# A change to a kernel

A Trainium2 kernel in raw Bass. Each change is traced through the code before it is run; then its result is given, and at the end why.

## The inputs

From the reference program:

~~~python
kernel_name = 'mk_lm_tower_d1_tok_ids768_r4_3e7bb3'
~~~

The reference program's inputs, by name, type and shape:

~~~text
x: int32 [64, 128]
fside_BSS_adj_cooc: float32 [64, 128, 128]
itok_BS_1_30519: int32 [64, 128]
fside_BSS_adj_het: float32 [64, 128, 128]
itok_BS_0_30521: int32 [64, 128]
fside_BSS_adj_isg: float32 [64, 128, 128]
itok_BS_1_30520: int32 [64, 128]
L0_tok_word_emb: float32 [30522, 192]
L0_tok_pos_emb: float32 [128, 192]
L0_tok_W_cooc: float32 [16, 192]
L0_tok_b_cooc: float32 [16]
L0_tok_W_het: float32 [16, 192]
L0_tok_b_het: float32 [16]
L0_tok_W_isg: float32 [16, 192]
L0_tok_b_isg: float32 [16]
L0_tok_W_proj: float32 [192, 240]
L0_tok_b_proj: float32 [192]
L0_tok_ln_gamma: float32 [192]
L0_tok_ln_beta: float32 [192]
L0_attn_w1: float32 [16, 3]
L0_attn_b1: float32 [16]
L0_attn_w2: float32 [16, 16]
L0_attn_b2: float32 [16]
L0_attn_w3: float32 [192, 16]
L0_attn_b3: float32 [192]
L0_attn_freq: float32 [16]
L0_attn_deltas_abs: float32 [192]
L0_attn_bias: float32 [192]
L0_ffn_Wr: float32 [8, 192]
L0_ffn_Wi: float32 [8, 768, 192]
L0_ffn_bi: float32 [8, 768]
L0_ffn_Wo: float32 [8, 192, 768]
L0_ffn_bo: float32 [8, 192]
~~~

## The kernel

This version passes the check below. Parts that the changes do not touch are left out, as marked.

~~~python
from contextlib import ExitStack
import concourse.bass as bass
from concourse import mybir
B, S, D = 64, 128, 192
V = 30522
GRAPHS, GD = 3, 16
E, F = 8, 768
D0 = 128
D1 = D - D0
PG = D1 + GRAPHS * GD
Q = 4
NQ = B // Q
FC = F // 128
WI, WO = 2 * F, FC * D
WE = WI + WO
UP, DOWN = WI + FC, WO + D
BLOB = UP + DOWN
XROW = 2 * D + 4
TS = 256
NT = (2 * B * S + E * (TS - 1)) // TS
NC = NT * TS // 128
CC = 8
NCH = D // CC
RING = 4
KG = GRAPHS * Q
QG = 4
GRP = QG * Q
NG = NQ // QG
XR = D // D1
HC = D // 2
PIECES = ((0, 8), (8, 24), (32, 32))
GROUPS = ((0, 32), (32, 32))
HALF = B // 2
W3 = 3
WB = 2
ROUNDS = -(-NT // WB)
FIRST = 3
AHEAD = 5
RX = 6
RY = 4
TG = 16
TB = B // TG
PICKS = 2 * TB
ID_0 = float((127 + 7 - B) * S)
NFFT = 2 * S
EPS_TOK, EPS_LN = 1e-12, 1e-5
TWO_PI = 6.283185307179586
# ... lines 48 to 50 left out
MAGIC = 12582912.0
SPARE = 2 * TS
LATE = 8
def tower(nc, t, out):
    fp32, bf16, i32, u32 = mybir.dt.float32, mybir.dt.bfloat16, mybir.dt.int32, mybir.dt.uint32
    ALU, ACT, AX = mybir.AluOpType, mybir.ActivationFunctionType, mybir.AxisListType
    ctx = ExitStack()
    with ctx:
        def sb(name, shape, dt=fp32):
            return ctx.enter_context(nc.sbuf_tensor(name, shape, dt))
        def sem(name):
            return ctx.enter_context(nc.semaphore(name))
        def repeat(ap, at, n):
            dims = [list(d) for d in ap.ap]
            dims.insert(at, [0, n])
            return bass.AP(tensor=ap.tensor, offset=ap.offset, ap=dims)
        def reverse(ap):
            dims = [list(d) for d in ap.ap]
            step, n = dims[-1]
            dims[-1] = [-step, n]
            return bass.AP(tensor=ap.tensor, offset=ap.offset + step * (n - 1), ap=dims)
        def after(eng, semaphore, value):
            if not isinstance(value, int) or value > 0:
                eng.wait_ge(semaphore, value)
        def steps(eng, n, body, first=1, last=0):
            for it in range(first):
                body(it)
            with eng.Fori(first, n - last) as it:
                body(it)
            for it in range(n - last, n):
                body(it)
        out_rows = out[0:B * S, :].rearrange("(b s) d -> b s d", s=S)
        kpad_d = nc.dram_tensor("kpad_d", (D, NFFT), fp32).ap()
        xtab_d = nc.dram_tensor("xtab_d", (B * S, XROW // 2), fp32).ap()
        blob_d = nc.dram_tensor("blob_d", (E, 128, BLOB), fp32).ap()
        def parts(room):
            up_w, down_w = room[:, 0:UP], room[:, UP:BLOB]
            return (up_w[:, 0:WI // 2].bitcast(bf16), up_w[:, WI // 2:WI].bitcast(bf16), up_w[:, WI:UP],
                    down_w[:, 0:WO // 2].bitcast(bf16), down_w[:, WO // 2:WO].bitcast(bf16), down_w[:, WO:DOWN])
        ident = sb("ident", [128, 128])
        identb = sb("identb", [128, 128], bf16)
        tri = sb("tri", [128, 128], bf16)
        ones_b = sb("ones_b", [128, 128], bf16)
        zero_f = sb("zero_f", [128, 2, D])
        iota_f = sb("iota_f", [128, 256])
        iota_r = sb("iota_r", [128, NC, 2], bf16)
        cst = sb("cst", [128, 128 + 128 + 256 + 128 + 1 + NC + 2 * TG])
        powers = cst[:, 641 + NC:641 + NC + 2 * TG].rearrange("p (k g) -> p k g", k=2)
        mean_w = sb("mean_w", [128, Q])
        cs = sb("cs", [128, 2, KG])
        ids_i = sb("ids_i", [128, 1 + GRAPHS, B], i32)
        wp0 = sb("wp0", [128, D])
        wp1 = sb("wp1", [PG, D])
        posb = sb("posb", [128, D])
        scale_shift = sb("scale_shift", [128, 2 * D])
        gamma, beta = scale_shift[:, 0:D], scale_shift[:, D:2 * D]
        wg = sb("wg", [128, 2, GRAPHS, 128])
        gbias = sb("gbias", [128, 1])
        wr = sb("wr", [128, XR, 128])
        onesf = sb("onesf", [128, E])
        junk = sb("junk", [128, 1])
        filt = sb("filt", [128, 2, 4])
        net = sb("net", [16, 16 + D + 3 + 16 + S])
        w2T, w3T, net_cols = net[:, 0:16], net[:, 16:16 + D], net[:, 16 + D:19 + D]
        w1T, net_z = net[0:3, 19 + D:35 + D], net[0:3, 35 + D:35 + D + S]
        kT = sb("kT", [128, 2, NFFT])
        emb_g = sb("emb_g", [128, 2, Q, D])
        ev_g = sb("ev_g", [128, 2, GRAPHS, Q, D])
        adj_s = sb("adj_s", [128, 2, GRAPHS, Q, 128])
        gt_s = sb("gt_s", [128, 2, KG])
        xt0 = sb("xt0", [128, 2, Q * 128])
        xt1 = sb("xt1", [128, 2, Q * 128])
        ys = sb("ys", [128, 2, Q, D])
        stats = sb("stats", [128, GRP, 6])
        mv = sb("mv", [128, GRP, 2])
        rs = sb("rs", [128, 3, HALF])
        ln1 = sb("ln1", [128, Q])
        ln2 = sb("ln2", [128, 2, 2, Q])
        ln3 = sb("ln3", [128, 2, B])
        Hs = sb("Hs", [128, B, D])
        start = Hs[:, B - 8:B, :].rearrange("p b d -> p (b d)")
        share_w = Hs[:, B - 9, 0:128]
        pos, bproj = start[:, 0:D], start[:, D:2 * D]
        posT0, posT1 = start[:, 2 * D:2 * D + 128], start[0:D1, 2 * D + 128:2 * D + 256]
        dec = start[:, 2 * D + 256:2 * D + 512].rearrange("p (c t) -> p c t", c=2)
        sinb = start[0:16, 2 * D + 512:2 * D + 1152].rearrange("p (n t) -> p n t", n=5)
        U_room = sb("U", [128, max(D * B, B * XROW // 2)])
        U = U_room[:, 0:D * B]
        Ut = U.rearrange("p (c b) -> p c b", b=B)
# ... lines 140 to 151 left out
        wsm = sb("wsm", [128, 4, B])
        rt = ev_g[:, :, :, :, :].rearrange("p a g q d -> p (a g q d)")
        toep = rt[:, 0:RING * CC * 128].rearrange("p (a c t) -> p a c t", a=RING, c=CC)
        at = [0]
        def carve(n):
            at[0] += n
            assert at[0] <= 2 * GRAPHS * Q * D
            return rt[:, at[0] - n:at[0]]
        oh = carve(2 * E * B).rearrange("p (k b e) -> p k b e", k=2, e=E)
# ... lines 161 to 163 left out
        def of_group(room, g):
            first, n = GROUPS[g]
            return room[:, E * first:E * (first + n)].rearrange("p (e b) -> p e b", e=E)
        cnt = carve(4 * E).rearrange("p (a e) -> p a e", a=4)
        slot = carve(2 * B)
# ... lines 169 to 186 left out
        def sums(i):
            return bank[5 + i // 2][:, (i % 2) * NC:(i % 2 + 1) * NC]
# ... lines 189 to 191 left out
        def carve_h(n):
            at_h[0] += n
            assert at_h[0] <= D * B
            return flat[:, at_h[0] - n:at_h[0]]
# ... lines 196 to 203 left out
        bank = [ctx.enter_context(nc.psum_tensor(f"bank{i}", [128, 512], fp32)) for i in range(8)]
# ... lines 205 to 209 left out
        filt_arg = sem("filt_arg")
        kpad_stored = sem("kpad_stored")
        kready = sem("kready")
        dec_done = sem("dec_done")
        pos_done = sem("pos_done")
        pos_t = sem("pos_t")
        pos_ts = sem("pos_ts")
        adj_in = [sem(f"adj_in{p}") for p in range(2)]
        emb_in = [sem(f"emb_in{p}") for p in range(2)]
        ev_in = [[sem(f"ev_in{p}{j}") for j in range(GRAPHS)] for p in range(2)]
        pool_turn = sem("pool_turn")
        sp_turn = sem("sp_turn")
        summed = sem("summed")
        colsum = sem("colsum")
        cs_ready = sem("cs_ready")
        emb_t = sem("emb_t")
        xt_ready = sem("xt_ready")
        gvec = sem("gvec")
        gt_ready = sem("gt_ready")
        gfeat = sem("gfeat")
        gfeat_ready = sem("gfeat_ready")
        proj = sem("proj")
        proj_read = sem("proj_read")
        ln_ready = sem("ln_ready")
        rows_done = sem("rows_done")
        moments_done = sem("moments_done")
        w_in = sem("w_in")
        w_hi = sem("w_hi")
        w_lo = sem("w_lo")
        w_out = sem("w_out")
        toep_in = [sem(f"toep_in{s}") for s in range(RING)]
        turned = sem("turned")
        conv = sem("conv")
        conv_read = sem("conv_read")
        rest_done = sem("rest_done")
        ln_done = sem("ln_done")
        xrow_out = sem("xrow_out")
# ... lines 247 to 284 left out
        N_LOADS = 17
        def landed_by(q):
            return 16 * (q // 2 + 1)
        def store_expert(eng, e):
            eng.wait_ge(w_lo, e + 1)
            eng.dma_start(blob_d[bass.ds(e, 1), :, :].rearrange("e p x -> p (e x)"), blob[:, :]).then_inc(w_out, 16)
        @block.sync
        def _(sp):
            n = [0]
            def load(dst, src):
                n[0] += 1
                sp.dma_start(dst, src).then_inc(loaded, 16)
            sp.dma_start(ids_i[:, :, :], t["ids"].rearrange("p (j b) -> p j b", j=1 + GRAPHS)).then_inc(ids_in, 16)
            load(cst[:, :], t["cst"])
            load(wp0[:, :], t["WpT"][0:D0, :])
            load(wp1[:, :], t["WpT"][D0:D0 + PG, :])
            load(pos[:, :], t["pos"])
            load(bproj[:, :], t["b_proj"].partition_broadcast(128))
            load(scale_shift[:, :], t["gamma_beta"].partition_broadcast(128))
            pitch = 2 * GRAPHS * 128
            for c, first, rows in ((0, 0, D0), (1, 128 - D1, D1)):
                own = bass.AP(tensor=wg, offset=first * pitch + c * GRAPHS * 128 + D1,
                              ap=[[pitch, rows], [128 + GD, GRAPHS], [1, GD]])
                load(own, t["WgT"][c * D0:c * D0 + rows, :].rearrange("d (j g) -> d j g", j=GRAPHS))
            load(gbias[D1:PG, :], t["gbias"])
            for h in range(2):
                e = slice(h * E, (h + 1) * E)
                load(wr[:, h, e], t["WrT"][0:D0, :])
                load(wr[h * D1:(h + 1) * D1, 2, e], t["WrT"][D0:D, :])
            load(filt[:, 0, 0:3], t["filt"][0:D0, :])
            load(filt[0:D1, 1, 0:3], t["filt"][D0:D, :])
            load(net[:, 0:19 + D], t["net"])
            load(net[0:3, 19 + D:35 + D + S], t["net_in"])
            assert n[0] == N_LOADS, n[0]
            def load_adj(i, p):
                for j in range(GRAPHS):
                    sp.dma_start(adj_s[:, p, j, :, :].rearrange("p r h -> p (r h)"),
                                 t["adj"][j][bass.ds(i * Q, Q), :, :].rearrange("b (c r) h -> (b c) (r h)", r=Q)).then_inc(adj_in[p], 16)
            def load_expert(e):
                sp.dma_start(wst[:, :], t["wsrc"][bass.ds(e, 1), :, :].rearrange("e p x -> p (e x)")).then_inc(w_in, 16)
                bi, bo = parts(blob)[2], parts(blob)[5]
                sp.dma_start(bi, t["bi"][bass.ds(e, 1), :, :].rearrange("e p x -> p (e x)")).then_inc(w_in, 16)
                sp.dma_start(bo,
                              t["bo"][bass.ds(e, 1), :, :].rearrange("e o x -> o (e x)").to_broadcast([128, D])).then_inc(w_in, 16)
            load_adj(0, 0)
            load_adj(1, 1)
            load_expert(0)
            with sp.Fori(0, NQ // 2 - 1) as it:
                for p in range(2):
                    sp.wait_ge(colsum, 2 * it + p + 1)
                    load_adj(2 * it + p + 2, p)
                sp.wait_ge(w_out, 16 * (it + 1))
                sp.sem_inc(sp_turn, 1)
                load_expert(it + 1)
            sp.wait_ge(kready, 2)
            sp.dma_start(kpad_d[0:D0, :], kT[:, 0, :]).then_inc(kpad_stored, 16)
            sp.dma_start(kpad_d[D0:D, :], kT[0:D1, 1, :]).then_inc(kpad_stored, 16)
            sp.wait_ge(kpad_stored, 32)
            def load_toep(c, s):
                src = bass.AP(tensor=kpad_d.tensor, offset=c * (CC * NFFT), ap=[[1, 128], [NFFT, CC], [1, 128]])
                sp.dma_start(toep[:, s, :, :], src).then_inc(toep_in[s], 16)
            sp.wait_ge(gvec, NQ)
            for s in range(RING):
                load_toep(s, s)
            store_expert(sp, E - 1)
            with sp.Fori(1, NCH // RING) as it:
                for s in range(RING):
                    sp.wait_ge(turned, it * RING + s + 1 - RING)
                    load_toep(it * RING + s, s)
            def store_rows(g):
                sp.dma_start(out_rows[bass.ds(g * GRP, GRP), :, :].rearrange("b s d -> s b d"),
                             Hs[:, bass.ds(g * GRP, GRP), :]).then_inc(h_out, 16)
            def store_inputs(g):
                sp.wait_ge(wts_done, g // 2 + 1)
                sp.sem_inc(sp_turn, 1)
                sp.wait_ge(ln_done, QG * (g + 1))
                sp.sem_inc(sp_turn, 1)
                sp.dma_start(xtab_d[bass.ds(g * (GRP * S), GRP * S), :].rearrange("(b s) x -> s b x", s=S),
                             xrow_f[:, bass.ds(g * GRP, GRP), :]).then_inc(xrow_out, 16)
            sp.wait_ge(cast_done, 1)
# ... lines 365 to 374 left out
            def expert(q):
                return sp.value_load(eid[0:1, bass.ds(q, 1)], min_val=0, max_val=E - 1)
            def load_up(e, w):
                sp.dma_start(wbuf[w][:, 0:UP], blob_d[bass.ds(e, 1), :, 0:UP].rearrange("e p x -> p (e x)")).then_inc(wi_in[w], 16)
            def load_down(e, w):
                sp.dma_start(wbuf[w][:, UP:BLOB], blob_d[bass.ds(e, 1), :, UP:BLOB].rearrange("e p x -> p (e x)")).then_inc(wo_in[w], 16)
# ... lines 381 to 383 left out
            def reload_up(q, w):
                e, held = expert(q), expert(q - WB)
                sp.wait_ge(gelu, FC // 2 * (q - WB + 1))
                sp.sem_inc(sp_turn, 1)
                with sp.If(e != held):
                    load_up(e, w)
                with sp.Else():
                    sp.sem_inc(wi_in[w], 16)
            def reload_down(q, w):
                e, held = expert(q), expert(q - WB)
                sp.wait_ge(biased, q - WB + 1)
                sp.sem_inc(sp_turn, 1)
                with sp.If(e != held):
                    load_down(e, w)
                with sp.Else():
                    sp.sem_inc(wo_in[w], 16)
            def reload(it):
                for w in range(WB):
                    q = WB * it + w
                    if isinstance(q, int) and q >= NT:
                        break
                    reload_up(q, w)
                    if not (isinstance(q, int) and q == WB):
                        reload_down(q - 1, 1 - w)
            reload(1)
            with sp.Fori(2, ROUNDS - 1) as it:
                reload(it)
            reload(ROUNDS - 1)
            reload_down(NT - 1, (NT - 1) % WB)
            sp.wait_ge(h_out, 16 * (NG + 1))
            for h in range(2):
                for a in range(2):
                    sp.wait_ge(scat[h][a], landed_by(NT - 1 - (NT - 1 - a) % 2))
        @block.gpsimd
        def _(pool):
            def gathers(i):
                p = i % 2
                if i > 0:
                    pool.wait_ge(ev_in[1 - p][0], 16 * Q * ((i - 1) // 2 + 1))
                after(pool, emb_t, i - 1)
                for b in range(Q):
                    pool.indirect_dma_start(emb_g[:, p, b, :], None, t["word_emb"],
                                            bass.IndirectOffsetOnAxis(ap=ids_i[:, 0, i * Q + b:i * Q + b + 1], axis=0)).then_inc(emb_in[p], 16)
                after(pool, gvec, i - 1)
                for j in range(GRAPHS):
                    if j == 2:
                        pool.wait_ge(emb_in[p], 16 * Q * (i // 2 + 1))
                    elif i > 0:
                        pool.wait_ge(ev_in[1 - p][j + 1], 16 * Q * ((i - 1) // 2 + 1))
                    for b in range(Q):
                        pool.indirect_dma_start(ev_g[:, p, j, b, :], None, t["word_emb"],
                                                bass.IndirectOffsetOnAxis(ap=ids_i[:, 1 + j, i * Q + b:i * Q + b + 1], axis=0)).then_inc(ev_in[p][j], 16)
            pool.wait_ge(ids_in, 16)
            for i in range(NQ):
                gathers(i)
            for c in range(D0 // CC, NCH):
                k = c * CC - D0
                pool.wait_ge(conv_read, c + 1)
                nc.gpsimd.tensor_copy(rest_h[:, :, k:k + CC], Hs[:, :, c * CC:(c + 1) * CC]).then_inc(rest_done, 1)
            def fetch(q):
                after(pool, hid, q - RX + 1)
                for h in range(2):
                    pool.indirect_dma_start(xg_f[:, q % RX, h, :], None, xtab_d,
                                            bass.IndirectOffsetOnAxis(ap=id_g[:, 2 * q + h:2 * q + h + 1], axis=0)).then_inc(xg_in[q % RX], 16)
            def add_rows(q):
                before = held[q] if q in held else landed_by(q - 1)
                for h in range(2):
                    if q > 1:
                        pool.wait_ge(scat[h][q % 2], landed_by(q - 2))
                    if q > 0:
                        pool.wait_ge(scat[h][(q - 1) % 2], before)
                        pool.sem_inc(pool_turn, 1)
                pool.wait_ge(yo_ready, q + 1)
                for h in range(2):
                    pool.indirect_dma_start(out, bass.IndirectOffsetOnAxis(ap=id_s[:, 2 * q + h:2 * q + h + 1], axis=0), yo[:, q % RY, h, :], None,
                                            compute_op=ALU.add).then_inc(scat[h][q % 2], 16)
            pool.wait_ge(xrow_out, 16 * NG)
            pool.wait_ge(w_out, 16 * E)
            pool.wait_ge(ids_done, 1)
            for q in range(FIRST):
                fetch(q)
            held = {NT - LATE + k: pool.value_load(late[0:1, k:k + 1], min_val=landed_by(NT - LATE - 3), max_val=landed_by(NT - 2)) for k in range(LATE)}
            pool.wait_ge(h_out, 16 * (NG + 1))
            fetched = FIRST
            for q in range(NT):
                while fetched < min(NT, q + FIRST + 1 + min(q // 2, AHEAD - FIRST)):
                    fetch(fetched)
                    fetched += 1
# ... lines 472 to 476 left out
        def _(pe):
            mm = nc.tensor.matmul
            pe.wait_ge(loaded, 16 * N_LOADS)
            mm(bank[7][0:16, 0:128], w1T, net_z, start=True, stop=True).then_inc(filt_step, 1)
            nc.tensor.transpose(bank[1][:, 0:128], pos[:, 0:D0], cst[:, 0:128])
            nc.tensor.transpose(bank[1][0:D1, 128:256], pos[:, D0:D], cst[:, 0:128]).then_inc(pos_t, 1)
            pe.wait_ge(pos_ts, 1)
            mm(bank[2][:, 0:D], posT0[:, :], wp0[:, :], start=True, stop=False)
            mm(bank[2][:, 0:D], posT1[:, :], wp1[0:D1, :], start=False, stop=True).then_inc(pos_t, 1)
            pe.wait_ge(cast_done, 1)
            for r in range(XR):
# ... lines 488 to 490 left out
            def filter_layer(n):
                pe.wait_ge(filt_in, n)
                if n == 1:
                    mm(bank[7][0:16, 128:256], w2T, sinb[:, 3, :], start=True, stop=True).then_inc(filt_step, 1)
                else:
                    mm(bank[7][:, 256:384], w3T[:, 0:D0], sinb[:, 4, :], start=True, stop=True)
                    mm(bank[7][0:D1, 384:512], w3T[:, D0:D], sinb[:, 4, :], start=True, stop=True).then_inc(filt_step, 1)
                    pe.wait_ge(kready, 2)
            def column_means(i, p):
                pe.wait_ge(summed, i + 1)
                after(pe, cs_ready, i)
                for j in range(GRAPHS):
                    k = p * KG + j * Q
                    last = mm(bank[0][:, k:k + Q], adj_s[:, p, j, 0, :], mean_w[:, :], start=True, stop=True)
                last.then_inc(colsum, 1)
            def turn_embeddings(it, i, p):
                after(pe, xt_ready, i)
                pe.wait_ge(emb_in[p], 16 * Q * (it + 1))
                for b in range(Q):
                    nc.tensor.transpose(bank[1][:, b * 128:(b + 1) * 128], emb_g[:, p, b, 0:D0], ident[:, :])
                    last = nc.tensor.transpose(bank[2][0:D1, b * 128:(b + 1) * 128], emb_g[:, p, b, D0:D], ident[:, :])
                last.then_inc(emb_t, 1)
            def graph_vectors(it, i, p):
                pe.wait_ge(cs_ready, i + 1)
                after(pe, gfeat_ready, i)
                for j in range(GRAPHS):
                    pe.wait_ge(ev_in[p][j], 16 * Q * (it + 1))
                    for b in range(Q):
                        k = j * Q + b
                        mm(bank[3][:, k:k + 1], ev_g[:, p, j, b, 0:D0], cs[:, p, k:k + 1], start=True, stop=True)
                        last = mm(bank[3][:, 16 + k:17 + k], ev_g[:, p, j, b, D - 128:D], cs[:, p, k:k + 1], start=True, stop=True)
                last.then_inc(gvec, 1)
            def graph_features(i):
                pe.wait_ge(gt_ready, i + 1)
                for j in range(GRAPHS):
                    for c in range(2):
                        last = mm(bank[3][:, 256:256 + Q], wg[:, c, j, :], gt_s[:, c, j * Q:(j + 1) * Q],
                                  start=j == 0 and c == 0, stop=j == GRAPHS - 1 and c == 1)
                last.then_inc(gfeat, 1)
            def project(i, p):
                after(pe, proj_read, i - 1)
                pe.wait_ge(gfeat_ready, i + 1)
                for b in range(Q):
                    ps = bank[4 + 2 * p + b // 2][:, (b % 2) * D:(b % 2 + 1) * D]
                    mm(ps, xt0[:, p, b * 128:(b + 1) * 128], wp0[:, :], start=True, stop=False)
                    last = mm(ps, xt1[0:PG, p, b * 128:(b + 1) * 128], wp1[:, :], start=False, stop=True)
                last.then_inc(proj, 1)
            def pair(it):
                for p in range(2):
                    i = 2 * it + p
                    opening = isinstance(it, int) and it == 0
                    turn_embeddings(it, i, p)
                    if not (isinstance(i, int) and i == NQ - 1):
                        column_means(i + 1, 1 - p)
                    graph_vectors(it, i, p)
                    graph_features(i)
                    if opening and p == 1:
                        filter_layer(2)
                    project(i, p)
                    if opening and p == 0:
                        filter_layer(1)
            column_means(0, 0)
            steps(pe, NQ // 2, pair, last=1)
            pe.wait_ge(rows_done, NQ)
            def chunk(it, s):
                c = it * RING + s
                pe.wait_ge(turned, c + 1)
                for k in range(CC):
                    n = 2 if k < CC - 1 else 1
                    last = mm(bank[6 + s % 2][:, k * B:(k + n) * B], tp[:, s % 2, k, :],
                              Ut[:, bass.ds(c * CC + k, n), :].rearrange("p c b -> p (c b)"), start=True, stop=True)
                last.then_inc(conv, 1)
            for s in range(RING):
                if s >= 2:
# ... lines 565 to 570 left out
            def turn_quad(i):
                if i == 0:
                    pe.wait_ge(conv_read, NCH)
                after(pe, xnT_ready, i - 1)
                to = (bank[1], bank[2]) if i % 2 == 0 else (bank[5], bank[6])
                for h in range(Q // 2):
                    b = i * Q + 2 * h
                    if i == 0 and h == 0:
                        pe.wait_ge(rest_done, NCH - D0 // CC)
                    for c, part in enumerate((Hs[:, b, 0:D0], Hs[:, b + 1, 0:D0], rest_h[:, b:b + 2, :].rearrange("p b d -> p (b d)"))):
                        c += XR * h
                        last = nc.tensor.transpose(to[c // 4][:, c % 4 * 128:c % 4 * 128 + 128], part, ident[:, :])
                last.then_inc(xn_t, 1)
            def score(i):
                p = i % 2
                g = next(k for k, (first, n) in enumerate(GROUPS) if i * Q < first + n)
                pe.wait_ge(xnT_ready, i + 1)
                after(pe, chosen, g - 1)
                for h in range(Q // 2):
                    at_h = (i * Q - GROUPS[g][0] + 2 * h) * E
                    for r in range(XR):
                        last = mm(bank[3 + g % 2][:, at_h:at_h + 128], xnT[:, p, XR * h + r, :], wr[:, r, :], start=r == 0, stop=r == XR - 1)
                last.then_inc(logits, 1)
            def rank(g):
                pe.wait_ge(hot_ready, g + 1)
                first, n = GROUPS[g]
                place = bank[7][:, E * first:E * (first + n)]
                by_row = lambda ap: ap.rearrange("p e b -> p b e")
                mm(place, tri[:, :], by_row(of_group(ohb, g)), start=True, stop=False)
                last = mm(place, ones_b[:, :], by_row(of_group(cum, g)), start=False, stop=g == 0)
                for k in range(g):
                    ends = of_group(cum, k)[:, :, GROUPS[k][1] - 1]
                    last = mm(place, ones_b[:, :], repeat(ends, 1, n), start=False, stop=k == g - 1)
                last = mm(bank[0][:, 0:E], ones_b[:, :], of_group(cum, g)[:, :, n - 1], start=g == 0, stop=g == len(GROUPS) - 1)
                last.then_inc(ranks, 1)
            pe.wait_ge(router_ready, 1)
            turn_quad(0)
            for i in range(NQ):
                if i + 1 < NQ:
                    turn_quad(i + 1)
                score(i)
# ... lines 612 to 617 left out
            for x in (5, 6):
                mm(bank[x][:, 0:2 * NC], zero_b, ramp, start=True, stop=False)
            for g in range(TG):
                pe.wait_ge(hot_p_ready, g + 1)
# ... lines 622 to 628 left out
            def idle_passes(n):
                for _ in range(n):
                    mm(bank[2][:, 0:128], zero_b, identb[:, :], start=True, stop=True)
            idle_passes(45)
            pe.wait_ge(ids_done, 1)
            idle_passes(40)
            xT_ps = bank[0][:, :].bitcast(bf16)
            def turn_rows(q):
                pe.wait_ge(x_lo, q + 1)
                for h in range(2):
                    for c in range(3):
                        last = nc.tensor.transpose(xT_ps[:, c * TS + h * 128:c * TS + h * 128 + 128],
                                                   xs[:, q % 2, h, c * 128:(c + 1) * 128], identb[:, :])
                last.then_inc(xg_t, 1)
            def up_tile(q):
# ... lines 644 to 648 left out
                for f in range(FC):
                    if f % 2 == 0:
                        after(pe, gelu, FC // 2 * (q - 1) + f // 2 + 1)
                    ps = bank[2 + f // 2][:, (f % 2) * TS:(f % 2 + 1) * TS]
                    a = slice(f * 128, (f + 1) * 128)
                    r = slice(F + f * 128, F + (f + 1) * 128)
                    mm(ps, hi[:, a], x0, start=True, stop=False)
                    mm(ps, hi[:, a], x2, start=False, stop=False)
                    mm(ps, lo[:, a], x0, start=False, stop=False)
                    mm(ps, hi[:, r], x1, start=False, stop=False)
                    last = mm(ps, lo[:, r], x1, start=False, stop=True)
                    if f % 2:
                        last.then_inc(up, 1)
            def down_tile(q):
# ... lines 663 to 665 left out
                pe.wait_ge(hid, q + 1)
                after(pe, biased, q - W3 + 1)
                for h in range(2):
                    ps = bank[5 + w][:, h * D:(h + 1) * D]
                    for f in range(FC):
                        c = slice(f * D, (f + 1) * D)
                        n = slice(h * 128, (h + 1) * 128)
                        mm(ps, hh[w][:, f, n], hi[:, c], start=f == 0, stop=False)
                        mm(ps, hh[w][:, f, n], lo[:, c], start=False, stop=False)
# ... lines 675 to 685 left out
        def _(act):
            f = nc.scalar.activation
            act.wait_ge(pos_t, 1)
            f(posT0[:, :], bank[1][:, 0:128], ACT.Copy)
            f(posT1[:, :], bank[1][0:D1, 128:256], ACT.Copy).then_inc(pos_ts, 1)
            def filter_sine(n):
                act.wait_ge(filt_arg, n + 1)
                f(sinb[:, 3 + n, :], sinb[:, 2, :], ACT.Sin).then_inc(filt_in, 1)
            def filter_decay():
                trow = cst[:, 512:640]
                f(dec[:, 0, :], trow, ACT.Exp, scale=filt[:, 0, 3:4])
                f(dec[0:D1, 1, :], trow[0:D1, :], ACT.Exp, scale=filt[0:D1, 1, 3:4]).then_inc(dec_done, 1)
            filter_sine(0)
            act.wait_ge(cast_done, 1)
            act.wait_ge(loaded, 16 * N_LOADS)
            def column_copy(i, p):
                act.wait_ge(colsum, i + 1)
                after(act, gvec, i - 1)
                f(cs[:, p, :], bank[0][:, p * KG:(p + 1) * KG], ACT.Copy).then_inc(cs_ready, 1)
            def embedding_copy(i, p):
                act.wait_ge(emb_t, i + 1)
                after(act, proj, i - 1)
                f(xt0[:, p, :], bank[1][:, :], ACT.Copy)
                f(xt1[0:D1, p, :], bank[2][0:D1, :], ACT.Copy).then_inc(xt_ready, 1)
            def graphs(i, p):
                act.wait_ge(gvec, i + 1)
                f(gt_s[:, 0, :], bank[3][:, 0:KG], ACT.Copy)
                f(gt_s[:, 1, :], bank[3][:, 16:16 + KG], ACT.Copy).then_inc(gt_ready, 1)
                act.wait_ge(gfeat, i + 1)
                f(xt1[D1:PG, p, :].rearrange("p (b s) -> p b s", b=Q), repeat(bank[3][D1:PG, 256:256 + Q], 2, 128), ACT.Relu,
                  bias=gbias[D1:PG, :]).then_inc(gfeat_ready, 1)
            def normal(i, p):
                act.wait_ge(ln_ready, i + 1)
                for b in range(Q):
                    last = f(Ut[:, :, bass.ds(i * Q + b, 1)].rearrange("p c b -> p (c b)"),
                             Hs[:, bass.ds(i * Q + b, 1), :].rearrange("p b d -> p (b d)"), ACT.Identity,
                             scale=ln2[:, p, 0, b:b + 1], bias=ln2[:, p, 1, b:b + 1])
                last.then_inc(rows_done, 1)
            def split_hi(e):
                act.wait_ge(w_in, 48 * (e + 1))
                f(parts(blob)[0], wst[:, 0:WI], ACT.Copy)
                f(parts(blob)[3], wst[:, WI:WE], ACT.Copy).then_inc(w_hi, 1)
            def pairs(it):
                for p in range(2):
                    i = 2 * it + p
                    embedding_copy(i, p)
                    if not (isinstance(i, int) and i == NQ - 1):
                        column_copy(i + 1, 1 - p)
                    graphs(i, p)
# ... lines 735 to 741 left out
                if not (isinstance(it, int) and it > 0):
                    store_expert(act, it)
            column_copy(0, 0)
            steps(act, NQ // 2, pairs, last=1)
            def turn(it, s):
                act.wait_ge(toep_in[s], 16 * (it + 1))
                after(act, conv, it * RING + s - 1)
                f(tp[:, s % 2, :, :], reverse(toep[:, s, :, :]), ACT.Copy).then_inc(turned, 1)
            turn(0, 0)
            turn(0, 1)
            normal(NQ - 1, 1)
            for s in range(2, RING):
                turn(0, s)
            with act.Fori(1, NCH // RING) as it:
                for s in range(RING):
                    turn(it, s)
            def seeds(k):
                first, n = PIECES[k]
                b = slice(first, first + n)
                act.wait_ge(var_ready, k + 1)
                f(seed[:, 1, b], seed[:, 0, b], ACT.Sqrt, scale=-2.0).then_inc(seed_ready, 1)
            def turned_for(b):
                return max(0, min(NQ, -(-((b + 1) * XROW // 2 - 72 * B) // (Q * D1))))
            def row_part(b):
                if b % Q == 0:
                    act.wait_ge(moments_done, next(k for k, (first, n) in enumerate(PIECES) if b < first + n) + 1)
                last = f(xrow_f[:, b, 0:D], Hs[:, b, :], ACT.Identity, scale=ln3[:, 0, b:b + 1], bias=ln3[:, 1, b:b + 1])
                if b % Q == Q - 1:
                    last.then_inc(ln_done, 1)
            def turned_parts(i):
                p = i % 2
                src = (bank[1], bank[2]) if p == 0 else (bank[5], bank[6])
                act.wait_ge(xn_t, i + 1)
                after(act, logits, i - 1)
                f(xnT[:, p, 0:4, :], src[0][:, :].rearrange("p (c n) -> p c n", c=4), ACT.Copy)
                f(xnT[:, p, 4:6, :], src[1][:, 0:256].rearrange("p (c n) -> p c n", c=2), ACT.Copy).then_inc(xnT_ready, 1)
            def gap_exp(h):
                act.wait_ge(gap_ready, h + 1)
                b = slice(h * HALF, (h + 1) * HALF)
                f(wsm[:, 1, b], wsm[:, 0, b], ACT.Exp).then_inc(exp_done, 1)
            f(junk[:, :], mean_w[:, 0:1], ACT.Sqrt)
            done = 0
            for i in range(NQ):
                turned_parts(i)
                if i in (0, 5, 12):
                    seeds((0, 5, 12).index(i))
                if i == NQ - 1:
                    gap_exp(0)
                while done < min(3 * (i - 1), 8 + 3 * max(0, i - 6)):
                    assert turned_for(done) <= i + 1
                    row_part(done)
# ... lines 793 to 798 left out
            for g in range(TG):
                act.wait_ge(hot_q_ready, g + 1)
                after(act, pick_used, g - 1)
                for k in range(2):
                    m = slice(k * TB // 2, (k + 1) * TB // 2)
                    last = f(hot_s[:, g % 2, m, :, :], hot_q[:, g % 2, m, :, :], ACT.Copy, scale=powers[:, k, g:g + 1])
                last.then_inc(hot_s_ready, 1)
            def row_hi(q):
                act.wait_ge(xg_in[q % RX], 32 * (q // RX + 1))
                after(act, xg_t, q - 1)
                f(xs[:, q % 2, :, 0:D], xg_f[:, q % RX, :, 0:D], ACT.Copy).then_inc(x_hi, 1)
            row_hi(0)
            act.wait_ge(h_out, 16 * (NG + 1))
            def hidden(q, w):
                bi = parts(wbuf[q % WB])[2]
                for c in range(0, FC, 2):
                    act.wait_ge(up, FC // 2 * q + c // 2 + 1)
                    for d in (c, c + 1):
                        ps = bank[2 + c // 2][:, (d % 2) * TS:(d % 2 + 1) * TS]
                        f(hh[w][:, d, :], ps, ACT.Gelu, bias=bi[:, d:d + 1])
                        last = f(hf[w][:, d, :], ps, ACT.Gelu, bias=bi[:, d:d + 1])
                    last.then_inc(gelu, 1)
            for q in range(NT):
                if q + 1 < NT:
                    row_hi(q + 1)
                after(act, down, q - W3 + 1)
                hidden(q, q % W3)
        @block.vector
        def _(dve):
            v = nc.vector
            fence = dve.drain
            dve.wait_ge(loaded, 16 * N_LOADS)
            v.tensor_copy(ident[:, :], cst[:, 0:128])
            v.tensor_copy(identb[:, :], cst[:, 0:128])
            v.tensor_scalar(tri[:, :], cst[:, 128:256], -1.0, None, ALU.add)
            v.tensor_copy(iota_f[:, :], cst[:, 256:512])
            v.tensor_copy(iota_r[:, :, :], repeat(cst[:, 256:256 + NC], 2, 2))
            v.memset(ones_b[:, :], 1.0)
            v.memset(zero_f[:, :, :], 0.0)
            v.memset(mean_w[:, :], 0.0)
            for h in range(2):
                v.memset(wr[:, h, (1 - h) * E:(2 - h) * E], 0.0)
                v.memset(wr[h * D1:(h + 1) * D1, 2, (1 - h) * E:(2 - h) * E], 0.0)
            v.memset(wr[:, :, 2 * E:128], 0.0)
            v.memset(share_w, 1.0 / D)
            v.memset(onesf[:, :], 1.0)
            v.tensor_scalar(rev_e[:, :], cst[:, 256:256 + E], -1.0, float(E), ALU.mult, ALU.add)
            fence()
            for b in range(Q):
                v.memset(mean_w[b * 128 // Q:(b + 1) * 128 // Q, b:b + 1], 1.0 / 128)
            v.memset(kT[:, :, S:NFFT], 0.0)
            v.memset(wg[0:128 - D1, 1, :, :], 0.0)
            for j in range(GRAPHS):
                for c, first in ((0, 0), (1, 128 - D1)):
                    v.memset(wg[first:128, c, j, 0:D1 + j * GD], 0.0)
                    v.memset(wg[first:128, c, j, D1 + (j + 1) * GD:128], 0.0)
            v.tensor_scalar(filt[:, 0, 3:4], filt[:, 0, 0:1], -1.0, None, ALU.mult)
            v.tensor_scalar(filt[0:D1, 1, 3:4], filt[0:D1, 1, 0:1], -1.0, None, ALU.mult).then_inc(cast_done, 1)
            def filter_argument(n):
                dve.wait_ge(filt_step, n + 1)
                fence()
                v.tensor_scalar(sinb[:, 0, :], bank[7][0:16, n * 128:(n + 1) * 128], net_cols[:, n:n + 1], net_cols[:, 2:3], ALU.add, ALU.mult)
                fence()
                v.tensor_scalar(sinb[:, 1, :], sinb[:, 0, :], 1.0 / TWO_PI, MAGIC, ALU.mult, ALU.add)
                fence()
                v.tensor_scalar(sinb[:, 1, :], sinb[:, 1, :], MAGIC, None, ALU.subtract)
                src = sinb[:, 0, :]
                if n:
                    dve.wait_ge(filt_in, n)
# ... lines 868 to 871 left out
                fence()
                v.tensor_scalar(sinb[:, 2, :], sinb[:, 2, :], 3.1415925, -3.1415925, ALU.min, ALU.max).then_inc(filt_arg, 1)
            def filter_taps():
                dve.wait_ge(filt_step, 3)
                dve.wait_ge(dec_done, 1)
                for c, n in ((0, D0), (1, D1)):
                    kk = kT[0:n, c, 0:S]
                    v.tensor_scalar(kk, bank[7][0:n, 256 + 128 * c:384 + 128 * c], filt[0:n, c, 1:2], 1.0 / NFFT, ALU.add, ALU.mult)
                    fence()
                    v.tensor_tensor(kk, kk, dec[0:n, c, :], ALU.mult)
                    fence()
                    v.tensor_tensor(kT[0:n, c, S - 1:S], kT[0:n, c, S - 1:S], filt[0:n, c, 2:3], ALU.add).then_inc(kready, 1)
# ... lines 884 to 886 left out
            for h in range(2):
                e = slice(h * E, (h + 1) * E)
                half = slice(h * D1, (h + 1) * D1)
                v.tensor_tensor(wr[:, h, e], wr[:, h, e], bank[5][:, e], ALU.subtract)
                last = v.tensor_tensor(wr[half, 2, e], wr[half, 2, e], bank[5][half, e], ALU.subtract)
# ... lines 892 to 908 left out
            def aggregate(n):
                fence()
                for b in range(n):
                    v.bn_aggr(mv[:, b, :], stats[:, b, :])
                fence()
            def moments(n, src):
                for b in range(n):
                    v.bn_stats(stats[:, b, :], src(b))
                aggregate(n)
            def rows(i, p):
                dve.wait_ge(proj, i + 1)
                for h in range(Q // 2):
                    last = v.tensor_tensor(ys[:, p, 2 * h:2 * h + 2, :], bank[4 + 2 * p + h][:, 0:2 * D].rearrange("p (b d) -> p b d", b=2),
                                           repeat(posb[:, :], 1, 2), ALU.add)
                last.then_inc(proj_read, 1)
                fence()
                moments(Q, lambda b: ys[:, p, b, :])
# ... lines 926 to 938 left out
            def split_lo(e):
                dve.wait_ge(w_hi, e + 1)
                hi_up, lo_up, _, hi_down, lo_down, _ = parts(blob)
                v.tensor_tensor(lo_up, wst[:, 0:WI], hi_up, ALU.subtract)
                v.tensor_tensor(lo_down, wst[:, WI:WE], hi_down, ALU.subtract).then_inc(w_lo, 1)
            def row_sums(i, p, turn):
                dve.wait_ge(adj_in[p], 16 * GRAPHS * turn)
                a = adj_s[:, p, :, :, :]
                v.tensor_tensor(a[:, :, 0:2, :], a[:, :, 0:2, :], a[:, :, 2:4, :], ALU.add)
                fence()
                v.tensor_tensor(a[:, :, 0, :], a[:, :, 0, :], a[:, :, 1, :], ALU.add).then_inc(summed, 1)
# ... lines 950 to 952 left out
            def pairs(it):
                if not (isinstance(it, int) and it == NQ // 2 - 1):
                    row_sums(2 * it + 2, 0, it + 2)
                rows(2 * it, 0)
                if isinstance(it, int) and it == 0:
                    filter_argument(1)
                    filter_taps()
                if not (isinstance(it, int) and it > 0):
                    split_lo(it)
                if not (isinstance(it, int) and it == NQ // 2 - 1):
                    row_sums(2 * it + 3, 1, it + 2)
                rows(2 * it + 1, 1)
# ... lines 965 to 970 left out
            def add_conv(it, s):
                c = it * RING + s
                dve.wait_ge(conv, c + 1)
                h = Hs[:, :, bass.ds(c * CC, CC)]
                v.tensor_tensor(h, h, bank[6 + s % 2][:, :].rearrange("p (c b) -> p b c", b=B), ALU.add).then_inc(conv_read, 1)
            fence()
            def block_stats(r, places):
                for b in places:
                    v.bn_stats(hstats[:, b, r, :], Hs[:, b:b + 1, r * D1:(r + 1) * D1].rearrange("p b d -> p (b d)"))
# ... lines 980 to 992 left out
            def variances(k):
                first, n = PIECES[k]
                block_stats(2, range(first, first + n))
                fence()
                for b in range(first, first + n):
                    v.bn_aggr(hmv[:, b, :], hstats[:, b, :, :])
                fence()
                b = slice(first, first + n)
                v.tensor_scalar(seed[:, 0, b], hmv[:, b, 1], EPS_LN, -0.5, ALU.add, ALU.mult).then_inc(var_ready, 1)
# ... lines 1002 to 1015 left out
            def choices(g):
                first, n = GROUPS[g]
                b = slice(first, first + n)
                dve.wait_ge(logits, (first + n) // Q)
                lg = bank[3 + g % 2][:, 0:n * E].rearrange("p (b e) -> p b e", b=n)
                rev = repeat(rev_e[:, :], 1, n)
# ... lines 1022 to 1038 left out
            def hot_sum(g):
                first, n = GROUPS[g]
                b = slice(first, first + n)
                flat_e = lambda ap: ap.rearrange("p e b -> p (e b)")
                v.tensor_tensor(of_group(ohb, g).rearrange("p e b -> p b e"), oh[:, 0, b, :], oh[:, 1, b, :], ALU.add)
                fence()
                v.tensor_tensor_scan(flat_e(of_group(cum, g)), flat_e(seg), flat_e(of_group(ohb, g)), 0.0,
                                     ALU.mult, ALU.add).then_inc(hot_ready, 1)
            def gaps(h):
                b = slice(h * HALF, (h + 1) * HALF)
                v.tensor_tensor(wsm[:, 0, b], wsm[:, 0, b], ln3[:, 0, b], ALU.mult).then_inc(gap_ready, 1)
            def shares(h):
                b = slice(h * HALF, (h + 1) * HALF)
                dve.wait_ge(exp_done, h + 1)
                v.tensor_scalar(wsm[:, 2, b], wsm[:, 1, b], 1.0, None, ALU.add)
                fence()
                v.reciprocal(wsm[:, 3, b], wsm[:, 2, b])
                fence()
                v.tensor_copy(xrow_f[:, b, D], wsm[:, 3, b])
                v.scalar_tensor_tensor(xrow_f[:, b, D + 1], wsm[:, 1, b], 1.0, wsm[:, 3, b], ALU.subtract, ALU.mult).then_inc(wts_done, 1)
# ... lines 1059 to 1099 left out
            def one_hot(out, places, g, width):
                here = places[:, g, :, :].rearrange("p k (m i) -> p (k m) i", i=2)
                return v.tensor_tensor(out, repeat(iota_r[:, 0:width, :], 1, PICKS // 2), repeat(here, 2, width), ALU.is_equal)
            for g in range(TG):
# ... lines 1104 to 1107 left out
                if g == 1:
                    dve.wait_ge(eid_turned, 1)
                    v.tensor_scalar(eid[:, :], bank[1][0:1, 0:NT], float(E - 1), None, ALU.min).then_inc(eid_done, 1)
            raw = bank[1][0:1, :]
            assert (NT - LATE) % 2 == 1
# ... lines 1113 to 1144 left out
            def row_lo(q):
                dve.wait_ge(x_hi, q + 1)
                rows, split = xg_f[:, q % RX, :, :], xs[:, q % 2, :, :]
                v.tensor_tensor(split[:, :, D:D + D1], rows[:, :, D0:D], split[:, :, D0:D], ALU.subtract)
                v.tensor_tensor(split[:, :, D + D1:2 * D], rows[:, :, 0:D0], split[:, :, 0:D0], ALU.subtract).then_inc(x_lo, 1)
            def transposed(q, w):
                dve.wait_ge(xg_t, q + 1)
                v.tensor_copy(xgT[:, w, :, :], bank[0][:, :].bitcast(bf16)[:, 0:3 * TS].rearrange("p (c n) -> p c n", c=3)).then_inc(xgT_ready, 1)
            def weights(q, w):
                for h in range(2):
                    v.scalar_tensor_tensor(wk[:, w, h:h + 1], xg_f[:, q % RX, h, D + 1:D + 2], row_k[:, 2 * q + h:2 * q + h + 1],
                                           xg_f[:, q % RX, h, D:D + 1], ALU.mult, ALU.add)
            def split_hidden(q, w, blocks):
                for c in blocks:
                    dve.wait_ge(gelu, FC // 2 * q + c // 2 + 1)
                    last = v.tensor_tensor(hl[w][:, c:c + 2, :], hf[w][:, c:c + 2, :], hh[w][:, c:c + 2, :], ALU.subtract)
                return last
            def bias_out(q):
                w, x = q % W3, q % RY
                for h in range(2):
                    if q >= RY:
                        dve.wait_ge(scat[h][q % 2], landed_by(q - RY))
                dve.wait_ge(down, q + 1)
                v.tensor_tensor(yo[:, x, :, :], bank[5 + w][:, 0:2 * D].rearrange("p (h d) -> p h d", h=2),
                                repeat(parts(wbuf[q % WB])[5], 1, 2), ALU.add).then_inc(biased, 1)
                fence()
                for h in range(2):
                    last = v.tensor_scalar(yo[:, x, h, :], yo[:, x, h, :], wk[:, w, h:h + 1], None, ALU.mult)
                last.then_inc(yo_ready, 1)
# ... lines 1174 to 1190 left out
def kernel(**inputs):
# ... lines 1192 to 1195 left out
    L = "L0_tok_"
# ... lines 1197 to 1200 left out
    cst = np.concatenate([np.eye(128, dtype=np.float32), (r[:, None] < r[None, :]).astype(np.float32),
                          np.tile(np.arange(256, dtype=np.float32), (128, 1)), np.tile(t[::-1], (128, 1)), r[:, None],
# ... lines 1203 to 1229 left out
    for name, x in arrays.items():
        feeds[f"in_{name}"] = np.ascontiguousarray(x)
        handles[name] = nc.dram_tensor(f"in_{name}", x.shape, mybir.dt.from_np(x.dtype), kind="ExternalInput").ap()
    handles["adj"] = [handles[f"adj{j}"] for j in range(GRAPHS)]
    out = nc.dram_tensor("out_0", (B * S + SPARE, D), mybir.dt.float32, kind="ExternalOutput").ap()
# ... lines 1235 to 1238 left out
~~~

## The check

Each version is built for the chip and then run in the instruction-level simulator with its race detector on. The run must end, and the outputs must be finite and agree with the reference within bounds. A version can fail by a data race, a semaphore race, a deadlock, NaN or inf, wrong values, a read of memory that it has not written, or a refusal by the build. The simulator fills memory that was never written with NaN and refuses most reads of bytes that still belong to an earlier tile.

## Change 1, to the kernel above

~~~diff
--- before.py
+++ after.py
@@ -97,7 +97,8 @@
         cst = sb("cst", [128, 128 + 128 + 256 + 128 + 1 + NC + 2 * TG])
         powers = cst[:, 641 + NC:641 + NC + 2 * TG].rearrange("p (k g) -> p k g", k=2)
         mean_w = sb("mean_w", [128, Q])
-        cs = sb("cs", [128, 2, KG])
+        cs = sb("cs", [128, 2, KG + 32])
+        pick_b = sb("pick_b", [128, Q])
         ids_i = sb("ids_i", [128, 1 + GRAPHS, B], i32)
         wp0 = sb("wp0", [128, D])
         wp1 = sb("wp1", [PG, D])
@@ -118,6 +119,7 @@
         ev_g = sb("ev_g", [128, 2, GRAPHS, Q, D])
         adj_s = sb("adj_s", [128, 2, GRAPHS, Q, 128])
         gt_s = sb("gt_s", [128, 2, KG])
+        gsum = [ev_g[:, p, 0, 0:GRAPHS, :].rearrange("p b d -> p (b d)") for p in range(2)]
         xt0 = sb("xt0", [128, 2, Q * 128])
         xt1 = sb("xt1", [128, 2, Q * 128])
         ys = sb("ys", [128, 2, Q, D])
@@ -225,6 +227,8 @@
         emb_t = sem("emb_t")
         xt_ready = sem("xt_ready")
         gvec = sem("gvec")
+        gsum_ready = sem("gsum_ready")
+        gpick = sem("gpick")
         gt_ready = sem("gt_ready")
         gfeat = sem("gfeat")
         gfeat_ready = sem("gfeat_ready")
@@ -343,7 +347,7 @@
             def load_toep(c, s):
                 src = bass.AP(tensor=kpad_d.tensor, offset=c * (CC * NFFT), ap=[[1, 128], [NFFT, CC], [1, 128]])
                 sp.dma_start(toep[:, s, :, :], src).then_inc(toep_in[s], 16)
-            sp.wait_ge(gvec, NQ)
+            sp.wait_ge(gpick, NQ)
             for s in range(RING):
                 load_toep(s, s)
             store_expert(sp, E - 1)
@@ -424,7 +428,7 @@
                 for b in range(Q):
                     pool.indirect_dma_start(emb_g[:, p, b, :], None, t["word_emb"],
                                             bass.IndirectOffsetOnAxis(ap=ids_i[:, 0, i * Q + b:i * Q + b + 1], axis=0)).then_inc(emb_in[p], 16)
-                after(pool, gvec, i - 1)
+                after(pool, gpick, i - 1)
                 for j in range(GRAPHS):
                     if j == 2:
                         pool.wait_ge(emb_in[p], 16 * Q * (i // 2 + 1))
@@ -515,11 +519,24 @@
                 after(pe, gfeat_ready, i)
                 for j in range(GRAPHS):
                     pe.wait_ge(ev_in[p][j], 16 * Q * (it + 1))
+                    if j == 2:
+                        after(pe, proj_read, i)
+                    n = min(D, 512 - j * D)
                     for b in range(Q):
                         k = j * Q + b
-                        mm(bank[3][:, k:k + 1], ev_g[:, p, j, b, 0:D0], cs[:, p, k:k + 1], start=True, stop=True)
-                        last = mm(bank[3][:, 16 + k:17 + k], ev_g[:, p, j, b, D - 128:D], cs[:, p, k:k + 1], start=True, stop=True)
+                        rows = slice(32 * b, 32 * b + 32)
+                        last = mm(bank[3][rows, j * D:j * D + n], cs[:, p, k:k + 32], ev_g[:, p, j, b, 0:n], start=True, stop=True)
+                for b in range(Q):
+                    k = 2 * Q + b
+                    last = mm(bank[5][32 * b:32 * b + 32, 2 * D:3 * D - n], cs[:, p, k:k + 32], ev_g[:, p, 2, b, n:D], start=True, stop=True)
                 last.then_inc(gvec, 1)
+            def graph_columns(i, p):
+                pe.wait_ge(gsum_ready, i + 1)
+                for j in range(GRAPHS):
+                    for c, first in ((0, 0), (1, D - 128)):
+                        last = mm(bank[3][:, 16 * c + j * Q:16 * c + (j + 1) * Q], gsum[p][:, j * D + first:j * D + first + 128], pick_b[:, :],
+                                  start=True, stop=True)
+                last.then_inc(gpick, 1)
             def graph_features(i):
                 pe.wait_ge(gt_ready, i + 1)
                 for j in range(GRAPHS):
@@ -543,6 +560,7 @@
                     if not (isinstance(i, int) and i == NQ - 1):
                         column_means(i + 1, 1 - p)
                     graph_vectors(it, i, p)
+                    graph_columns(i, p)
                     graph_features(i)
                     if opening and p == 1:
                         filter_layer(2)
@@ -701,7 +719,7 @@
             def column_copy(i, p):
                 act.wait_ge(colsum, i + 1)
                 after(act, gvec, i - 1)
-                f(cs[:, p, :], bank[0][:, p * KG:(p + 1) * KG], ACT.Copy).then_inc(cs_ready, 1)
+                f(cs[:, p, 0:KG], bank[0][:, p * KG:(p + 1) * KG], ACT.Copy).then_inc(cs_ready, 1)
             def embedding_copy(i, p):
                 act.wait_ge(emb_t, i + 1)
                 after(act, proj, i - 1)
@@ -709,6 +727,10 @@
                 f(xt1[0:D1, p, :], bank[2][0:D1, :], ACT.Copy).then_inc(xt_ready, 1)
             def graphs(i, p):
                 act.wait_ge(gvec, i + 1)
+                n = 3 * D - 512
+                f(gsum[p][:, 0:512], bank[3][:, :], ACT.Copy)
+                f(gsum[p][:, 512:3 * D], bank[5][:, 2 * D:2 * D + n], ACT.Copy).then_inc(gsum_ready, 1)
+                act.wait_ge(gpick, i + 1)
                 f(gt_s[:, 0, :], bank[3][:, 0:KG], ACT.Copy)
                 f(gt_s[:, 1, :], bank[3][:, 16:16 + KG], ACT.Copy).then_inc(gt_ready, 1)
                 act.wait_ge(gfeat, i + 1)
@@ -836,6 +858,8 @@
             v.memset(ones_b[:, :], 1.0)
             v.memset(zero_f[:, :, :], 0.0)
             v.memset(mean_w[:, :], 0.0)
+            v.memset(pick_b[:, :], 0.0)
+            v.memset(cs[:, :, :], 0.0)
             for h in range(2):
                 v.memset(wr[:, h, (1 - h) * E:(2 - h) * E], 0.0)
                 v.memset(wr[h * D1:(h + 1) * D1, 2, (1 - h) * E:(2 - h) * E], 0.0)
@@ -846,6 +870,7 @@
             fence()
             for b in range(Q):
                 v.memset(mean_w[b * 128 // Q:(b + 1) * 128 // Q, b:b + 1], 1.0 / 128)
+                v.memset(pick_b[b * 128 // Q:b * 128 // Q + 1, b:b + 1], 1.0)
             v.memset(kT[:, :, S:NFFT], 0.0)
             v.memset(wg[0:128 - D1, 1, :, :], 0.0)
             for j in range(GRAPHS):
~~~

### Trace

1. Hunks in order.
 - `cs` widens from `[128, 2, 12]` to `[128, 2, 44]`; new SBUF tile `pick_b` `[128, 4]`.
 - `gsum[p]` is a 576-column view of `ev_g[:, p, 0, 0:3, :]`.
 - New semaphores `gsum_ready` and `gpick`.
 - SP's wait before the Toeplitz loads moves from `gvec` to `gpick`.
 - Pool's wait before graph gathers moves from `gvec` to `gpick`.
 - `graph_vectors` puts 32-row results in banks 3 and 5, with a wait on `proj_read`; new `graph_columns`, called before `graph_features`.
 - `column_copy` writes only `cs[:, p, 0:KG]`.
 - `graphs` on ACT copies banks 3 and 5 to `gsum`, then waits on `gpick`.
 - DVE sets `pick_b` and zeroes `cs`.

2. Arithmetic of the first product. For graph j and batch b, k = 4j + b, and `cs[:, p, k:k + 32]` is the stationary operand (K=128, M=32). `ev_g[:, p, j, b, 0:n]` streams n columns. Output row 32b + m holds the sum over s of cs[s, k+m]·ev[s, d], so row 32b is the wanted vector. The largest k is 11 and ends at 43, inside 44. Columns 0 to 11 are the real means and 12 to 43 are zeros, so the other 31 rows are finite by-products.

3. Column ranges. n = min(192, 512 − 192j) gives 192, 192, 128, so bank 3 receives 0:192, 192:384 and 384:512. After the loop n is 128, and bank 5 receives `2 * D:3 * D - n` = 384:448, 64 columns from `ev_g[..., 128:192]`. Four values of b cover partitions 0 to 127. ACT reads all of bank 3 and bank 5 columns 384 to 447 (its n is 576 − 512 = 64), all written just before. No output crosses a bank.

4. Do the repeated `start=True` flags damage earlier columns? The Trainium skill's PSUM page says such a matmul clears has-written bits over the bank and the written quadrants, not the data. Each product is one matmul, so nothing accumulates across these groups. `graph_features` accumulates at 256:260 with its own start on the first of six, and no other matmul on the bank falls between them. Values survive.

5. Operand legality: output partitions start at 0, 32, 64, 96 with 32 rows. The tensor engine page allows column tiles at those starts and asks that the tile position follow the output's start partition. K is 128, so one row tile is used throughout; the hazard of different row tiles in a bank does not arise. The second product has K=128, M=128, N=4, all from SBUF.

6. The second product. `pick_b` is 1 at (32b, b) and 0 elsewhere, because b*128//4 is 32b. `gsum[p][:, j*D + first : +128]` with first 0 or 64 ends at most at 384 + 64 + 128 = 576. Output column b is row 32b, features 0:128 or 64:192, the same pair as the old `0:D0` and `D - 128:D`. Destinations 16c + 4j to 16c + 4j + 4 match ACT's reads at 0:12 and 16:28. Zero weights meet only finite rows.

7. Who writes `cs` and `pick_b` first? DVE memsets both before the first `fence()`, writes the ones after that fence, and increments `cast_done` afterwards. PE and ACT each wait on `cast_done` before using `cs`. The ones do not overtake the zeros because of the fence. `column_copy` for i overwrites parity p only after gvec ≥ i − 1, when `graph_vectors(i − 2)` has finished; the other parity is a separate row. The padding stays zero.

8. Does `gsum` overwrite gathers still needed, or get overwritten? ACT writes after gvec ≥ i + 1, which the last bank 5 matmul raises, after PE waited for all three `ev_in[p][j]`. The skill says matmuls complete in program order, so every read of `ev_g[:, p]` is over. For i=0, gathers(2) is next to target p=0, and `after(pool, gpick, 1)` holds it until `graph_columns(0)` has read `gsum[0]`. For i=10, gathers(12) needs gpick 11, that is iteration 10 finished. Gathers(1) writes only p=1. At the end `sp.wait_ge(gpick, NQ)` = 16 protects the `toep` alias of the same bytes. The moved waits are exactly what the reuse needs.

9. Bank 5 against DVE. `project` for p=0 uses bank 5 columns 0:384, and `rows` reads them. Is a PE write at 384:448 able to collide with that read? At j == 2, `after(pe, proj_read, i)` comes before the bank 5 loop. For i=1 it needs proj_read 1, so rows(0) has read; for i=15 it needs 15. For i=0 no wait is emitted, but DVE's earlier use of bank 5 is the `wr` subtraction. PE waits summed ≥ 1 in `column_means(0, 0)`, raised by `row_sums`, whose definition and calls follow that subtraction on DVE, with a fence inside. The printed order closes this, though the calling line itself is left out.

10. Bank 5 and bank 3 against ACT. ACT's two copies run after gvec i + 1; PE's next instruction is the wait on `gsum_ready`, so PE writes neither bank meanwhile. DVE's `rows(i)` needs `project(i)`, which follows `gfeat_ready`, so DVE is not in bank 5 while ACT reads it. The next `graph_vectors` waits on `gfeat_ready`, after ACT's last bank 3 read. `graph_columns` writes bank 3 only after ACT read it, and ACT reads columns only after `gpick`.

11. Could the stricter `proj_read` wait close a cycle? At i=1 PE needs rows(0), whose inputs are proj 1, already issued by PE. DVE reaches rows(0) after `row_sums(2, 0, 2)`, which needs only loads and colsum 1. At i=2 PE needs rows(1); before it DVE runs `filter_argument(1)`, `filter_taps`, `split_lo(0)` and `row_sums(3, 1, 2)`. Their inputs are `filter_layer(1)` and `filter_layer(2)`, both issued by PE before project(1), ACT's `filt_in` 1 and `dec_done` 1, loads and colsum 2, and `split_hi(0)`. The place of `split_hi` lies in the left-out part of ACT's `pairs`; that pair's own graphs need at most proj_read 1, which rows(0) gives before `split_lo(0)`. In later trips rows(2it + 1) likewise waits only on pair it. No cycle shows.

12. ACT raises `gsum_ready` before it waits on `gpick`, and PE waits the other way round, so that handshake runs: 1, 1 at i=0 and 16, 16 at i=15. Each of the two semaphores has one incrementing engine and one increment per i, so no wait is met by a foreign increment. SBUF grows by 272 bytes per partition before padding; the total cannot be formed from the printed lines.

13. Weighing up: no fault was found. The riskiest new access is the bank 5 write beside `rows`, closed by `after(pe, proj_read, i)`; next is the `gsum` alias, closed by Pool's `after(pool, gpick, i - 1)`. What remains open is the builder's handling of the 32-column tiles and the left-out lines. The forecast is a pass.

Verdict before the run: it passes the check (chance of passing: 87 in 100).

### Result

The version passed the check. It also gave the right result on a Trainium2 chip.

## Why change 1 passed

A near version failed with a data race:

~~~text
PsumBankConflict: PSUM bank conflict (core 0): DVE READ(bank7) and the earlier PE WRITE(bank7) both use PSUM bank 7, partitions 0-31, and nothing orders them: the earlier instruction is PE instruction #83 and engine DVE is only synchronized with PE instructions through #59.
Prior Instruction I-3104 :  PE Matmult out=[dt.float32@bank7_set+384:[[512, 32], [1, 64]]] in=[dt.float32@ev_g_set+3968:[[4608, 128], [1, 64]], dt.float32@cs_set+52:[[88, 128], [1, 32]]] start_tensor_calc=True stop_tensor_calc=True tile_size=(128, 32) tile_position=(0, 0) 
[cut]
~~~

From that version to this one:

~~~diff
--- before.py
+++ after.py
@@ -521,5 +521,5 @@
                     pe.wait_ge(ev_in[p][j], 16 * Q * (it + 1))
                     if j == 2:
-                        after(pe, proj_read, i - 1)
+                        after(pe, proj_read, i)
                     n = min(D, 512 - j * D)
                     for b in range(Q):
@@ -529,5 +529,5 @@
                 for b in range(Q):
                     k = 2 * Q + b
-                    last = mm(bank[5 + 2 * p][32 * b:32 * b + 32, 2 * D:3 * D - n], cs[:, p, k:k + 32], ev_g[:, p, 2, b, n:D], start=True, stop=True)
+                    last = mm(bank[5][32 * b:32 * b + 32, 2 * D:3 * D - n], cs[:, p, k:k + 32], ev_g[:, p, 2, b, n:D], start=True, stop=True)
                 last.then_inc(gvec, 1)
             def graph_columns(i, p):
@@ -730,5 +730,5 @@
                 n = 3 * D - 512
                 f(gsum[p][:, 0:512], bank[3][:, :], ACT.Copy)
-                f(gsum[p][:, 512:3 * D], bank[5 + 2 * p][:, 2 * D:2 * D + n], ACT.Copy).then_inc(gsum_ready, 1)
+                f(gsum[p][:, 512:3 * D], bank[5][:, 2 * D:2 * D + n], ACT.Copy).then_inc(gsum_ready, 1)
                 act.wait_ge(gpick, i + 1)
                 f(gt_s[:, 0, :], bank[3][:, 0:KG], ACT.Copy)
~~~

The weakest place is the 64-column remainder that every `graph_vectors` now writes with `mm(bank[5][32 * b:32 * b + 32, 2 * D:3 * D - n], ...)`, because DVE also reads banks 4 to 7. Bank 5 is read by `rows(i, 0)`; for i=1 `after(pe, proj_read, i)` requires proj_read 1, so rows(0) has read it first. For even i the same wait covers rows(i - 1), and with it all earlier rows.

In the near version the bank was `bank[5 + 2 * p]`, so p=1 wrote bank 7. The message names PE #83 writing bank 7 at column 384 in the first quadrant, and a DVE read of it with no order. The reader is not named. It is likely `filter_argument(1)`, which reads `bank[7][0:16, 128:256]` after filt_step 2, raised by `filter_layer(1)` before i=1's graph work. `rows(1)` waits for `proj` 2 and `filter_taps` for `filt_step` 3, both raised after that matmul, so neither fits. Disjoint columns do not help: the PSUM page makes the bank and quadrant the unit.

The wait at i - 1 emitted nothing at i=1. At i it gives proj_read 1, but DVE raises that before `filter_argument(1)`, so the wait alone would not order bank 7 (not run). The move to bank 5 removes that pair; the wait then makes bank 5 safe.

The trace in hindsight. The forecast was right. Step 9 decides it: it takes the bank 5 write against `rows` and closes it with `after(pe, proj_read, i)`, recounted as 1 at i=1 and 15 at i=15. Step 11 is false in "waits only on pair it": in the middle trips `it` is not an int, so `split_lo(it)` stands before rows(2it + 1) and waits w_hi it + 1, which depends on `w_in` 48(it + 1) and so on the expert loads. No cycle came of it. Step 9's call of `row_sums` and step 11's place of `split_hi` rested on left-out lines; the pass settles them for the simulator, together with the build's acceptance of the 32-column tiles and the space. The 272 bytes recount.

To carry over. When a matmul gets spare columns of a PSUM bank, list every other engine's reads of that bank and quadrant, one-time early phases such as the filter included, and check that a wait orders each one whatever columns it uses.
